# A change to a kernel

A Trainium2 kernel in Tile for eight cores. Each change is traced through the code before it is run; then its result is given, and at the end why.

## The inputs

From the reference program:

~~~python
kernel_name = 'mk_decoder_postln_d1_seqx_r4_14c534'
~~~

The reference program's inputs, by name, type and shape, before any split over the cores:

~~~text
x: bfloat16 [4, 512, 256]
ctx_1024: bfloat16 [4, 512, 256]
L0_attn_Wq: bfloat16 [256, 128]
L0_attn_Wk: bfloat16 [256, 128]
L0_attn_Wg1: bfloat16 [256, 16]
L0_attn_Wg2: bfloat16 [16, 128]
L0_attn_Wv: bfloat16 [256, 256]
L0_attn_Wg: bfloat16 [256, 256]
L0_attn_bg: bfloat16 [256]
L0_attn_Wo: bfloat16 [256, 256]
L0_xattn_W_q: bfloat16 [256, 256]
L0_xattn_W_k: bfloat16 [256, 256]
L0_xattn_W_v: bfloat16 [256, 256]
L0_xattn_W_o: bfloat16 [256, 256]
L0_xattn_b_o: bfloat16 [256]
L0_ffn_W_r: bfloat16 [256, 256]
L0_ffn_W_k: bfloat16 [256, 256]
L0_ffn_W_v: bfloat16 [256, 256]
L0_ffn_mu_r: bfloat16 [256]
L0_ffn_mu_k: bfloat16 [256]
~~~

## The kernel

This version passes the check below. Parts that the changes do not touch are left out, as marked.

~~~python
import numpy as np
import concourse.bass as bass
import concourse.tile as tile
from concourse import mybir
from concourse.libnrt import PhysicalAddress, get_dma_mask_from_physical, logical_to_physical_core_id
BF = mybir.dt.bfloat16
F32 = mybir.dt.float32
ACTF = mybir.ActivationFunctionType
ALU = mybir.AluOpType
AX = mybir.AxisListType
GROUPS = [list(range(8))]
def input_shard_spec():
    b = (("core_a", "core_b"), None, None)
    return {"x": b, "ctx_1024": b}
def _consts():
    p = np.arange(128)
    ident = np.eye(128)
    ones = np.ones((128, 128))
    ones128 = np.full((128, 128), 1.0 / 128.0)
    later = (p[:, None] > p[None, :]).astype(np.float64)
    ind = (p[:, None] // 8 == np.arange(16)[None, :]).astype(np.float64)
    bd = (p[:, None] // 8 == np.arange(256)[None, :] // 16).astype(np.float64)
    return np.concatenate([ident, ones, ones128, later, ind, bd], axis=1)
def _np_bf16(a):
    import ml_dtypes
    return np.ascontiguousarray(a).astype(ml_dtypes.bfloat16)
def kernel(tc: tile.TileContext, ins: dict, outs: list) -> None:
    nc = tc.nc
    out = outs[0]
    cst_d = nc.inline_tensor(_np_bf16(_consts()), name="cst_tab")
    qm = (np.arange(128)[:, None] // 16 == np.arange(8)[None, :]).astype(np.float64)
    qmask_d = nc.inline_tensor(_np_bf16(np.repeat(qm[:, :, None], 128, axis=2)), name="qmask_tab")
    core = np.zeros((8, 128, 1))
    core[1::2] = 1.0
    core_d = nc.inline_tensor(core.astype(np.float32), name="core_tab")
    from contextlib import ExitStack
    V, A, G = nc.vector, nc.scalar, nc.gpsimd
    mm = nc.tensor.matmul
    with ExitStack() as es:
        sb = es.enter_context(tc.sbuf_pool(name="sb", bufs=1))
        ps2 = es.enter_context(tc.psum_pool(name="ps2", bufs=2))
        ps = es.enter_context(tc.psum_pool(name="ps", bufs=3))
        psa = es.enter_context(tc.psum_pool(name="psa", bufs=1))
        def S(shape, dt, name):
            return sb.tile(shape, dt, name=name)
        def P2(shape, name, dt=F32):
            return ps2.tile(shape, dt, name=name, tag="big")
        def P1(shape, name, dt=F32):
            return ps.tile(shape, dt, name=name, tag="one")
        def PA(shape, name, dt=F32):
            return psa.tile(shape, dt, name=name, tag="av")
        es.enter_context(tc.manual_schedule())
        todo = []
        def at(t, fn, *a):
            todo.append((t, len(todo), fn, a))
        epsc = S([128, 1], F32, "epsc")
        eps8 = S([128, 1], F32, "eps8")
        c40 = S([128, 1], F32, "c40")
        zero = S([128, 128], BF, "zero")
# ... lines 60 to 66 stand in the diff
        V.memset(eps8[:], 8e-5)
        V.memset(c40[:], 40.0)
        V.memset(zero[:], 0.0)
        V.memset(recv[:], 0.0)
        x_d, c_d = ins["x"], ins["ctx_1024"]
        cst = S([128, 784], BF, "cst")
        xo = S([128, 2, 256], BF, "xo")
        xp = S([128, 2, 256], BF, "xp")
        ctx = S([128, 4, 256], BF, "ctx")
        flag = S([128, 1], F32, "flag")
        def wload(eng, name, cols, key):
            t = S([128, 2, cols], BF, name)
            eng.dma_start(out=t[:], in_=ins[key][:, :].rearrange("(n p) c -> p n c", p=128))
            return t
        def bload(eng, name, key):
            t = S([128, 256], BF, name)
            eng.dma_start(out=t[:], in_=ins[key][None, :].to_broadcast((128, 256)))
            return t
        wv = wload(nc.scalar, "wv", 256, "L0_attn_Wv")
        nc.scalar.dma_start(out=cst[:, 0:128], in_=cst_d[:, 0:128])
        nc.scalar.dma_start(out=wg1[:, :, 0:16], in_=ins["L0_attn_Wg1"][:, :].rearrange("(n p) c -> p n c", p=128))
        nc.scalar.dma_start(out=wg2[0:16, :], in_=ins["L0_attn_Wg2"][:, :])
        nc.scalar.preload_act_table_set("natural_log_exp_and_others")
        pid = nc.sync.partition_id()
        half = pid % 2
        nc.sync.dma_start(out=xo[:], in_=x_d[0, bass.ds(half * 256, 256), :].rearrange("(n p) c -> p n c", p=128))
        nc.sync.dma_start(out=xp[:], in_=x_d[0, 0:256, :].rearrange("(n p) c -> p n c", p=128))
        wk = wload(nc.sync, "wk", 128, "L0_attn_Wk")
        wq = wload(nc.sync, "wq", 128, "L0_attn_Wq")
        nc.sync.dma_start(out=flag[:], in_=core_d[bass.ds(pid, 1), :, :].rearrange("a p c -> p (a c)"))
        wg = wload(nc.sync, "wg", 256, "L0_attn_Wg")
        bg = bload(nc.sync, "bg", "L0_attn_bg")
        nc.sync.dma_start(out=ctx[:], in_=c_d[0].rearrange("(n p) c -> p n c", p=128))
        xwk = wload(nc.sync, "xwk", 256, "L0_xattn_W_k")
        xwv = wload(nc.sync, "xwv", 256, "L0_xattn_W_v")
        wo = wload(nc.sync, "wo", 256, "L0_attn_Wo")
        xwq = wload(nc.sync, "xwq", 256, "L0_xattn_W_q")
        bo = bload(nc.sync, "bo", "L0_xattn_b_o")
        xwo = wload(nc.sync, "xwo", 256, "L0_xattn_W_o")
        fwr = wload(nc.sync, "fwr", 256, "L0_ffn_W_r")
# ... lines 107 to 109 left out
        qmask = S([128, 8, 128], BF, "qmask")
        nc.gpsimd.dma_start(out=cst[:, 128:784], in_=cst_d[:, 128:784])
        with nc.allow_non_contiguous_dma(reason="256 two-byte values each"):
            nc.gpsimd.dma_start(out=mu[:, 0, :], in_=ins["L0_ffn_mu_r"].rearrange("(n p) -> p n", p=128))
            nc.gpsimd.dma_start(out=mu[:, 1, :], in_=ins["L0_ffn_mu_k"].rearrange("(n p) -> p n", p=128))
        nc.gpsimd.dma_start(out=qmask[:], in_=qmask_d[:, :, :])
        ident = cst[:, 0:128]
        ones = cst[:, 128:256]
# ... lines 118 to 120 left out
        bdm = cst[:, 528:784]
        va = S([128, 4, 16, 17], BF, "va")
        G.memset(va[:, :, :, 16:17], 1.0)
        def transpose(dst, src):
            nc.tensor.transpose(dst, src, ident)
        psum = {}
        def tsl(T):
            return slice(T * 128, (T + 1) * 128)
        def transposes(src, j, name):
            pt = psum[name] = P1([128, 2, 256], name, BF)
            for i in range(2):
                for c in range(2):
                    transpose(pt[:, c, i * 128 : (i + 1) * 128], src[:, j + i, c * 128 : (c + 1) * 128])
        wvc = S([128, 2, 256], BF, "wvc")
        wvm = S([128, 32], F32, "wvm")
        wvr = S([128, 2, 16, 16, 8], BF, "wvr")
        def head_means():
            V.tensor_reduce(wvm[:], wv[:].rearrange("p c (h v) -> p (c h) v", v=16), AX.X, ALU.add)
            V.tensor_scalar(wvm[:], wvm[:], 1.0 / 16.0, None, ALU.mult)
        def centre(c):
            V.tensor_tensor(
                wvc[:, c, :].rearrange("p (h v) -> p h v", v=16),
                wv[:, c, :].rearrange("p (h v) -> p h v", v=16),
                wvm[:, 16 * c : 16 * c + 16].unsqueeze(2).to_broadcast((128, 16, 16)),
                ALU.subtract,
            )
        def replicate(eng, c, b):
            eng.tensor_copy(
                out=wvr[:, c, 8 * b : 8 * b + 8],
                in_=wvc[:, c, :].rearrange("p (h v) -> p v h", v=16)[:, 8 * b : 8 * b + 8, :].unsqueeze(3).to_broadcast((128, 8, 16, 8)),
            )
        wg1T = S([128, 256], BF, "wg1T")
        wgg = S([128, 2, 128], BF, "wgg")
        def g1t():
            p = psum["g1"] = P1([128, 256], "g1p", BF)
            for c in range(2):
                transpose(p[:, c * 128 : (c + 1) * 128], wg1[:, c, :])
        def g12():
            p = psum["g12"] = P1([128, 2, 128], "ggp")
            for c in range(2):
                mm(p[:, c, :], lhsT=wg1T[:, c * 128 : (c + 1) * 128], rhs=wg2[:], start=True, stop=True)
        xoT = S([128, 2, 256], BF, "xoT")
        xpT = S([128, 2, 256], BF, "xpT")
        qkT = S([128, 2, 256], BF, "qkT")
        ga = S([128, 2, 128], F32, "ga")
# ... lines 166 to 182 stand in the diff
            G.memset(gz[:, :, 0:1], 0.0)
            G.tensor_copy(out=gz[:, :, 1:128], in_=g[:, 1, 1:128].unsqueeze(1).to_broadcast((128, 8, 127)))
        vrs = S([128, 2, 2, 8, 128], BF, "vrs")
        u = S([128, 2, 2, 8, 128], BF, "u")
        st = S([128, 2, 2, 8, 128], BF, "st")
        w = S([128, 2, 2, 8, 128], BF, "w")
        def values(name, T, b, j0=0, n=8):
            vr = psum[name] = P2([128, n, 128], name)
            for j in range(n):
                for c in range(2):
                    mm(vr[:, j, :], lhsT=wvr[:, c, 8 * b + j0 + j].rearrange("p h k -> p (h k)"), rhs=xoT[:, c, tsl(T)], start=c == 0, stop=c == 1)
        def vcopy(name, T, b):
            A.copy(out=vrs[:, T, b], in_=psum[name][:])
        def umul(eng, T, b, j0=0, n=8, name=None):
            src = psum[name][:] if name else vrs[:, T, b, j0 : j0 + n]
            eng.tensor_tensor(u[:, T, b, j0 : j0 + n], src, qkT[:, 0, tsl(T)].unsqueeze(1).to_broadcast((128, n, 128)), ALU.mult)
        def wmul(eng, T, b, j0=0, n=8):
            eng.tensor_tensor(w[:, T, b, j0 : j0 + n], st[:, T, b, j0 : j0 + n], qkT[:, 1, tsl(T)].unsqueeze(1).to_broadcast((128, n, 128)), ALU.mult)
        def scan(T, b, j, n=1):
            V.tensor_tensor_scan(
                st[:, T, b, j : j + n, :].rearrange("p j f -> p (j f)"),
                g[:, T, :] if n == 1 else gz[:, 0:n, :].rearrange("p j f -> p (j f)"),
                u[:, T, b, j : j + n, :].rearrange("p j f -> p (j f)"),
                0.0,
                ALU.mult,
                ALU.add,
            )
        def scans(T, b, j0, j1):
            for j in range(j0, j1):
                scan(T, b, j)
        at(2.6, head_means)
        at(3.5, centre, 0)
        at(3.5, g1t)
        at(3.9, lambda: V.tensor_copy(out=wg1T[:], in_=psum["g1"][:]))
        at(4.0, replicate, G, 0, 0)
        at(4.1, centre, 1)
        at(4.3, g12)
        at(4.45, replicate, V, 1, 0)
        at(4.5, transposes, xo, 0, "xoTp")
        at(5.0, lambda: V.tensor_copy(out=wgg[:], in_=psum["g12"][:]))
        at(5.0, replicate, G, 0, 1)
# ... lines 224 to 255 stand in the diff
        vt = S([128, 3, 256], BF, "vt")
        er = S([128, 3, 128], F32, "er")
        kt = S([128, 3, 128], BF, "kt")
        dec = S([128, 2, 128], F32, "dec")
        qd = S([128, 3, 128], BF, "qd")
        bds = S([128, 2, 256], BF, "bds")
        def tokens(name, w_, pool):
            p = psum[name] = pool([128, 3, 128], name)
            for i, (a, n) in enumerate(tm):
                for c in range(2):
                    mm(p[:, i, :], lhsT=(xoT, xpT)[a][:, c, tsl(n)], rhs=w_[:, c, :], start=c == 0, stop=c == 1)
        def tvalues(i):
            a, n = tm[i]
            p = psum["vp%d" % i] = P1([128, 256], "vp")
            for c in range(2):
                mm(p[:], lhsT=(xoT, xpT)[a][:, c, tsl(n)], rhs=wvc[:, c, :], start=c == 0, stop=c == 1)
        def tvcopy(i):
            p = psum["vp%d" % i]
            if tm[i][0]:
                A.activation(vt[:, i, :], p[:], ACTF.Copy, scale=flag[:])
            else:
                A.copy(out=vt[:, i, :], in_=p[:])
        def tgates_a():
            A.activation(gt[:], psum["kt"][:], ACTF.Abs)
            A.activation(gt[:], gt[:], ACTF.Exp, scale=-1.0)
            A.activation(gt[:], gt[:], ACTF.Ln, bias=1.0)
        def tgates_b():
            V.scalar_tensor_tensor(ltok[:], psum["kt"][:], 0.0, gt[:], ALU.min, ALU.subtract)
        def suffix():
            rp = psum["rp"] = P1([128, 3, 128], "rp")
            mm(rp[:, 0, :], lhsT=later, rhs=ltok[:, 0, :], start=True, stop=False)
            mm(rp[:, 0, :], lhsT=ones, rhs=ltok[:, 1, :], start=False, stop=True)
            mm(rp[:, 1, :], lhsT=later, rhs=ltok[:, 1, :], start=True, stop=True)
            mm(rp[:, 2, :], lhsT=later, rhs=ltok[:, 2, :], start=True, stop=True)
        def states():
            stp = psum["st"] = P1([128, 2, 256], "stp")
            mm(stp[:, 0, :], lhsT=kt[:, 0, :], rhs=vt[:, 0, :], start=True, stop=False)
            mm(stp[:, 0, :], lhsT=kt[:, 1, :], rhs=vt[:, 1, :], start=False, stop=True)
            mm(stp[:, 1, :], lhsT=kt[:, 2, :], rhs=vt[:, 2, :], start=True, stop=True)
        def decay(T):
            V.tensor_tensor_scan(dec[:, T, :], g[:, T, :], zero[:], 1.0, ALU.mult, ALU.add)
# ... lines 297 to 328 stand in the diff
        def gate_mm(T):
            zp = psum["z"] = P1([128, 256], "zp")
            for c in range(2):
                mm(zp[:], lhsT=xoT[:, c, tsl(T)], rhs=wg[:, c, :], start=c == 0, stop=False)
            mm(zp[:], lhsT=ones128, rhs=bg[:], start=False, stop=True)
        def gate_a(T):
            A.activation(zc[:, T, :], psum["z"][:], ACTF.Relu, bias=c40[:])
            A.activation(ez[:, T, :], zc[:, T, :], ACTF.Exp, scale=-1.0, bias=c40[:])
        def gate_b(T):
            A.activation(ez[:, T, :], ez[:, T, :], ACTF.Ln, bias=1.0)
# ... lines 339 to 352 stand in the diff
        qbds = S([128, 2, 2, 8, 128], BF, "qbds")
        mvs, rss = {}, {}
        def ln_stats(yp, name):
            st6 = S([128, 6], F32, name + "6")
            mvs[name] = S([128, 2], F32, name + "mv")
            V.bn_stats(out=st6[:], in_=yp)
            V.bn_aggr(out=mvs[name][:], in_=st6[:])
        def ln_rs(name):
            rs = rss[name] = S([128, 1], F32, name + "rs")
            A.activation(rs[:], mvs[name][:, 1:2], ACTF.Ln, bias=epsc[:])
            A.activation(rs[:], rs[:], ACTF.Exp, scale=-0.5)
        def ln_out(yp, name, dst):
            V.tensor_scalar(dst, yp, mvs[name][:, 0:1], rss[name][:], ALU.subtract, ALU.mult)
        def transpose_tile(src, name):
            pt = psum[name] = P1([128, 2, 128], name, BF)
            for c in range(2):
                transpose(pt[:, c, :], src[:, c * 128 : (c + 1) * 128])
        sqs = S([128, 2, 256], F32, "sqs")
        ss = S([128, 2, 16], F32, "ss")
        ogs = S([128, 2, 256], F32, "ogs")
        ogn = S([128, 2, 256], BF, "ogn")
        ogT = S([128, 2, 2, 128], BF, "ogT")
        x1T = S([128, 2, 2, 128], BF, "x1T")
        qs = S([128, 2, 2, 128], BF, "qs")
        def o_mm(T):
            op = psum["o%d" % T] = P1([128, 256], "op")
            opv = op[:].rearrange("p (h v) -> p h v", v=16)
            mm(op[:], lhsT=qd[:, T, :], rhs=bds[:, T, :], start=True, stop=False, skip_group_check=True)
            if T == 1:
                mm(op[:], lhsT=qd[:, 2, :], rhs=bds[:, 0, :], start=False, stop=False, skip_group_check=True)
            for b in range(2):
                for j in range(8):
                    mm(opv[:, :, 8 * b + j], lhsT=w[:, T, b, j, :], rhs=ind, start=False, stop=True, skip_group_check=True)
        def o_sq(T):
            op = psum["o%d" % T]
            A.activation(sqs[:, T, :], op[:], ACTF.Square)
        def o_sum(T):
            V.tensor_reduce(ss[:, T, :], sqs[:, T, :].rearrange("p (h v) -> p h v", v=16), AX.X, ALU.add)
            V.tensor_tensor(ogs[:, T, :], psum["o%d" % T][:], gate[:, T, :], ALU.mult)
        def o_rs(T):
            A.activation(ss[:, T, :], ss[:, T, :], ACTF.Ln, scale=1.0 / 16.0, bias=eps8[:])
            A.activation(ss[:, T, :], ss[:, T, :], ACTF.Exp, scale=-0.5)
        def o_norm(T):
            V.tensor_tensor(
                ogn[:, T, :].rearrange("p (h v) -> p h v", v=16),
                ogs[:, T, :].rearrange("p (h v) -> p h v", v=16),
                ss[:, T, :].unsqueeze(2).to_broadcast((128, 16, 16)),
                ALU.mult,
            )
        def y1_mm(T):
            yp = psum["y1%d" % T] = P1([128, 256], "y1")
            mm(yp[:], lhsT=ident, rhs=xo[:, T, :], start=True, stop=False)
            for c in range(2):
                mm(yp[:], lhsT=ogT[:, T, c, :], rhs=wo[:, c, :], start=False, stop=c == 1)
        def q_mm(T):
            qp = psum["q%d" % T] = P1([128, 2, 128], "qp")
            for d in range(2):
                for c in range(2):
                    mm(qp[:, d, :], lhsT=xwq[:, c, d * 128 : (d + 1) * 128], rhs=x1T[:, T, c, :], start=c == 0, stop=c == 1)
        def q_bd(T, d):
            V.tensor_tensor(qbds[:, T, d], qmask[:], qs[:, T, d, :].unsqueeze(1).to_broadcast((128, 8, 128)), ALU.mult)
        def evac(copy, dst, name):
            copy(out=dst, in_=psum[name][:])
        def tail(T, copy, times):
            n = "t%d" % T
            steps = [
                (o_mm, T),
                (o_sq, T),
                (o_sum, T),
                (o_rs, T),
                (o_norm, T),
                (transpose_tile, ogn[:, T, :], n + "og"),
                (evac, copy, ogT[:, T], n + "og"),
                (y1_mm, T),
                (lambda: ln_stats(psum["y1%d" % T][:], n + "l1"),),
                (ln_rs, n + "l1"),
                (lambda: ln_out(psum["y1%d" % T][:], n + "l1", x1s[:, T, :]),),
                (transpose_tile, x1s[:, T, :], n + "x1"),
                (evac, copy, x1T[:, T], n + "x1"),
                (q_mm, T),
                (evac, copy, qs[:, T], "q%d" % T),
                (q_bd, T, 0),
                (q_bd, T, 1),
            ]
# ... lines 437 to 451 stand in the diff
            p = psum["kc"] = P1([128, 512], "kcp")
            for c in range(2):
                mm(p[:], lhsT=xwk[:, c, d * 128 : (d + 1) * 128], rhs=ctxT[:, c, :], start=c == 0, stop=c == 1)
        def vc_mm(k):
            p = psum["vc%d" % k] = P1([128, 256], "vcp")
            for c in range(2):
                mm(p[:], lhsT=ctxT[:, c, k * 128 : (k + 1) * 128], rhs=xwv[:, c, :], start=c == 0, stop=c == 1)
# ... lines 459 to 473 stand in the diff
        wvT = S([128, 2, 256], BF, "wvT")
        fT = S([128, 2, 2, 256], BF, "fT")
        def mu_prep():
            G.tensor_copy(out=muf[:], in_=mu[:])
            G.tensor_scalar(omu[:], muf[:], -1.0, 1.0, ALU.mult, ALU.add)
        def f_tr(i, wf):
            pt = psum["f%d" % i] = P1([128, 2, 256], "fwt", BF)
            for d in range(2):
                for c in range(2):
                    transpose(pt[:, c, d * 128 : (d + 1) * 128], wf[:, d, c * 128 : (c + 1) * 128])
        def f_scale(i):
# ... lines 485 to 493 stand in the diff
                at(t + 0.7, f_scale, i)
        units = [(T, d, k) for T in (1, 0) for d in range(2) for k in range(4)]
        pts = {}
        def scores(n):
            T, d, k = units[n]
            scp = psum["s%d" % n] = P2([128, 8, 128], "scp")
            for hh in range(2):
                mm(scp[:, 4 * hh : 4 * hh + 4, :], lhsT=kcT[:, d, k * 128 : (k + 1) * 128], rhs=qbds[:, T, d, 4 * hh : 4 * hh + 4, :], start=True, stop=True)
        def expo(n):
            pts[n] = sb.tile([128, 8, 128], BF, name="pt", tag="pt", bufs=4)
            A.activation(pts[n][:], psum["s%d" % n][:], ACTF.Exp, scale=0.25)
        def av(n):
            T, d, k = units[n]
            if d + k == 0:
# ... lines 508 to 520 stand in the diff
        def a_norm(T):
            avp = psum["av%d" % T]
            V.reciprocal(rc[:, T, :], avp[:, :, 16])
            V.tensor_tensor(at_[:, T, :].rearrange("p (h v) -> p h v", v=16), avp[:, :, 0:16], rc[:, T, :].unsqueeze(2).to_broadcast((128, 16, 16)), ALU.mult)
        def y2_a(T):
            y2 = psum["y2%d" % T] = P1([128, 256], "y2")
            mm(y2[:], lhsT=ident, rhs=x1s[:, T, :], start=True, stop=False)
            mm(y2[:], lhsT=ones128, rhs=bo[:], start=False, stop=False)
        def y2_b(T):
            for c in range(2):
                mm(psum["y2%d" % T][:], lhsT=atT[:, T, c, :], rhs=xwo[:, c, :], start=False, stop=c == 1)
        def finish(T, times):
            n = "t%d" % T
            steps = [
                (a_norm, T),
                (transpose_tile, at_[:, T, :], n + "at"),
                (evac, V.tensor_copy, atT[:, T], n + "at"),
                (y2_a, T),
                (y2_b, T),
                (lambda: ln_stats(psum["y2%d" % T][:], n + "l2"),),
                (ln_rs, n + "l2"),
                (lambda: ln_out(psum["y2%d" % T][:], n + "l2", x2[:, T, :]),),
                (transpose_tile, x2[:, T, :], n + "x2"),
                (evac, V.tensor_copy, x2T[:, :, 1 + T * 128 : 129 + T * 128], n + "x2"),
            ]
# ... lines 546 to 555 stand in the diff
        y3 = S([128, 2, 256], F32, "y3")
# ... lines 557 to 585 stand in the diff
            V.tensor_tensor(y3[:, T, :], psum["fo%d" % T][:], er_[:, T, :], ALU.mult)
# ... lines 587 to 624 stand in the diff
        def send(arm, to, dst, src, sem):
            me = phys(arm, arm.logical % 8)
            pa = PhysicalAddress.from_phys(phys(arm, to), node_id=arm.node_id_4)
            cc.remote_dma(dst, src, remote_sem=sem, pid=pa.pnc, routing_id=pa.rid, dma_engine_mask=get_dma_mask_from_physical(me, phys(arm, to)))
        def incs(arm, senders, to):
            return sum(get_dma_mask_from_physical(phys(arm, r), phys(arm, to)).bit_count() for r in senders)
        ov = out[:, :, :].rearrange("b (h t p) c -> t p (b h) c", h=2, p=128)
        def exchange_last():
            G.tensor_copy(out=lastc[:], in_=x2T[:, :, 256])
            for arm in tc.SwitchCoreId([mybir.EngineType.Pool]):
                r = arm.logical % 8
                if r % 2 == 0:
                    send(arm, r + 1, recv[:], lastc[:], cc.sems[0])
                else:
                    cc.wait_inc(cc.sems[0], incs(arm, [r - 1], r), acquire=[recv[:]])
        def gather(T):
# ... lines 641 to 654 stand in the diff
~~~

## The check

Each version is built for the chip and then run in the instruction-level simulator with its race detector on. The run must end, and the outputs must be finite and agree with the reference within bounds. A version can fail by a data race, a semaphore race, a deadlock, NaN or inf, wrong values, a read of memory that it has not written, or a refusal by the build. The simulator fills memory that was never written with NaN and refuses most reads of bytes that still belong to an earlier tile. Tile gives a tile its slot at its first write; tiles of one tag take their slots in the order in which the code first writes them, while other ready work may be reordered; a deadlock over slots is found when the kernel is built.

## Change 1, to the kernel above

~~~diff
--- before.py
+++ after.py
@@ -60,7 +60,7 @@
         wg1 = S([128, 2, 128], BF, "wg1")
         wg2 = S([128, 128], BF, "wg2")
         recv = S([128, 2], BF, "recv")
-        every = S([128, 2, 8, 256], BF, "every")
+        every = [S([128, 8, 256], BF, f"every{T}") for T in range(2)]
         V.memset(wg1[:], 0.0)
         V.memset(wg2[:], 0.0)
         V.memset(epsc[:], 1e-5)
@@ -166,17 +166,19 @@
         lown = S([128, 2, 128], F32, "lown")
         g = S([128, 2, 128], F32, "g")
         gz = S([128, 8, 128], F32, "gz")
-        def lanes(name, w_):
-            p = psum[name] = P1([128, 256], name)
-            for c in range(2):
-                mm(p[:], lhsT=w_[:, c, :], rhs=xoT[:, c, :], start=c == 0, stop=c == 1)
+        def lanes(name, w_, T):
+            p = psum[name, T] = P1([128, 128], name)
+            for c in range(2):
+                mm(p[:], lhsT=w_[:, c, :], rhs=xoT[:, c, tsl(T)], start=c == 0, stop=c == 1)
+        def lcopy(name, i, T):
+            A.copy(out=qkT[:, i, tsl(T)], in_=psum[name, T][:])
         def gates_a(T):
-            A.activation(ga[:, T, :], psum["kg"][:, tsl(T)], ACTF.Abs)
+            A.activation(ga[:, T, :], psum["kg", T][:], ACTF.Abs)
             A.activation(ga[:, T, :], ga[:, T, :], ACTF.Exp, scale=-1.0)
         def gates_b(T):
             A.activation(ga[:, T, :], ga[:, T, :], ACTF.Ln, bias=1.0)
         def gates_c(T):
-            V.scalar_tensor_tensor(lown[:, T, :], psum["kg"][:, tsl(T)], 0.0, ga[:, T, :], ALU.min, ALU.subtract)
+            V.scalar_tensor_tensor(lown[:, T, :], psum["kg", T][:], 0.0, ga[:, T, :], ALU.min, ALU.subtract)
         def gates_d(T):
             A.activation(g[:, T, :], lown[:, T, :], ACTF.Exp, scale=1.0 / 16.0)
         def gates_rep():
@@ -224,32 +226,32 @@
         at(5.1, transposes, xp, 0, "xpTp")
         at(5.15, lambda: A.copy(out=xoT[:, :, 128:256], in_=psum["xoTp"][:, :, 128:256]))
         at(5.4, lambda: V.tensor_copy(out=xoT[:, :, 0:128], in_=psum["xoTp"][:, :, 0:128]))
-        at(5.5, lambda: A.copy(out=xpT[:], in_=psum["xpTp"][:]))
-        at(5.6, replicate, V, 1, 1)
-        at(5.7, lanes, "kg", wgg)
-        at(6.1, lanes, "k", wk)
-        at(6.3, gates_a, 1)
-        at(6.6, values, "vr10a", 1, 0, 0, 4)
-        at(6.9, lambda: A.copy(out=qkT[:, 0, :], in_=psum["k"][:]))
-        at(7.1, gates_b, 1)
-        at(7.4, gates_c, 1)
-        at(7.6, umul, V, 1, 0, 0, 4, "vr10a")
-        at(7.7, gates_d, 1)
-        at(8.1, values, "vr10b", 1, 0, 4, 4)
-        at(8.2, gates_rep)
-        at(8.3, scans, 1, 0, 0, 4)
-        at(9.7, umul, V, 1, 0, 4, 4, "vr10b")
-        at(10.6, scans, 1, 0, 4, 8)
-        at(9.0, values, "vr11", 1, 1)
-        at(10.4, vcopy, "vr11", 1, 1)
-        at(11.0, lanes, "q", wq)
-        at(11.6, lambda: A.copy(out=qkT[:, 1, :], in_=psum["q"][:]))
-        at(11.4, umul, G, 1, 1, 4, 4)
-        at(12.0, umul, V, 1, 1, 0, 4)
-        at(12.6, wmul, G, 1, 0)
-        at(13.0, scan, 1, 1, 0, 4)
-        at(14.5, scan, 1, 1, 4, 4)
-        at(16.2, wmul, V, 1, 1)
+        at(5.45, lambda: V.tensor_copy(out=xpT[:], in_=psum["xpTp"][:]))
+        at(5.6, lanes, "kg", wgg, 1)
+        at(5.7, lanes, "k", wk, 1)
+        at(5.8, replicate, V, 1, 1)
+        at(5.85, values, "vr10a", 1, 0, 0, 4)
+        at(5.9, gates_a, 1)
+        at(6.4, lcopy, "k", 0, 1)
+        at(6.5, gates_b, 1)
+        at(6.9, gates_c, 1)
+        at(7.0, umul, V, 1, 0, 0, 4, "vr10a")
+        at(7.1, gates_d, 1)
+        at(7.3, values, "vr10b", 1, 0, 4, 4)
+        at(7.5, gates_rep)
+        at(7.8, scans, 1, 0, 0, 4)
+        at(8.9, umul, V, 1, 0, 4, 4, "vr10b")
+        at(9.7, scans, 1, 0, 4, 8)
+        at(8.2, values, "vr11", 1, 1)
+        at(9.1, vcopy, "vr11", 1, 1)
+        at(10.0, lanes, "q", wq, 1)
+        at(10.6, lcopy, "q", 1, 1)
+        at(10.4, umul, G, 1, 1, 4, 4)
+        at(11.1, umul, V, 1, 1, 0, 4)
+        at(11.6, wmul, G, 1, 0)
+        at(12.0, scan, 1, 1, 0, 4)
+        at(14.0, scan, 1, 1, 4, 4)
+        at(15.5, wmul, V, 1, 1)
         tm = [(1, 0), (1, 1), (0, 0)]
         gt = S([128, 3, 128], F32, "gt")
         ltok = S([128, 3, 128], BF, "ltok")
@@ -297,32 +299,37 @@
         def qdecay():
             G.tensor_tensor(qd[:, 0:2, :], dec[:], qkT[:, 1, :].rearrange("p (t f) -> p t f", t=2), ALU.mult)
             G.tensor_scalar(qd[:, 2, :], qd[:, 1, :], dec[:, 0, 127:128], None, ALU.mult)
-        at(7.5, tokens, "kt", wgg, P1)
-        at(8.2, tgates_a)
-        at(9.65, tgates_b)
-        at(10.3, suffix)
-        at(10.8, tokens, "kp", wk, PA)
-        at(11.1, lambda: A.activation(er[:], psum["rp"][:], ACTF.Exp, scale=1.0 / 16.0))
+        at(6.9, tokens, "kt", wgg, P1)
+        at(7.6, tgates_a)
+        at(8.85, tgates_b)
+        at(9.2, suffix)
+        at(9.6, tokens, "kp", wk, PA)
+        at(10.2, lambda: A.activation(er[:], psum["rp"][:], ACTF.Exp, scale=1.0 / 16.0))
         for i in range(3):
-            at(11.3 + i * 0.3, tvalues, i)
-            at(11.9 + i * 0.4, tvcopy, i)
-        at(12.5, lambda: V.tensor_tensor(kt[:], psum["kp"][:], er[:], ALU.mult))
-        at(13.3, states)
-        at(14.3, lambda: V.tensor_tensor(bds[:], psum["st"][:], bdm.unsqueeze(1).to_broadcast((128, 2, 256)), ALU.mult))
-        at(12.9, gates_a, 0)
-        at(13.3, gates_b, 0)
-        at(13.7, gates_c, 0)
-        at(13.8, gates_d, 0)
-        at(14.2, decay, 1)
-        at(14.4, decay, 0)
-        at(14.7, qdecay)
-        at(13.0, values, "vr00", 0, 0)
-        at(14.1, vcopy, "vr00", 0, 0)
-        at(14.0, values, "vr01", 0, 1)
-        at(15.0, vcopy, "vr01", 0, 1)
-        at(15.8, umul, G, 0, 0, 0, 4)
-        at(16.9, umul, G, 0, 0, 4, 4)
-        at(18.0, umul, G, 0, 1)
+            at(10.3 + i * 0.3, tvalues, i)
+            at(10.8 + i * 0.4, tvcopy, i)
+        at(11.3, lambda: V.tensor_tensor(kt[:], psum["kp"][:], er[:], ALU.mult))
+        at(12.2, states)
+        at(13.2, lambda: V.tensor_tensor(bds[:], psum["st"][:], bdm.unsqueeze(1).to_broadcast((128, 2, 256)), ALU.mult))
+        at(11.3, lanes, "kg", wgg, 0)
+        at(11.4, lanes, "k", wk, 0)
+        at(11.5, lanes, "q", wq, 0)
+        at(11.9, gates_a, 0)
+        at(12.3, gates_b, 0)
+        at(12.35, lcopy, "k", 0, 0)
+        at(12.36, lcopy, "q", 1, 0)
+        at(12.7, gates_c, 0)
+        at(12.8, gates_d, 0)
+        at(13.2, decay, 1)
+        at(13.4, decay, 0)
+        at(13.7, qdecay)
+        at(12.3, values, "vr00", 0, 0)
+        at(14.3, vcopy, "vr00", 0, 0)
+        at(13.5, values, "vr01", 0, 1)
+        at(15.2, vcopy, "vr01", 0, 1)
+        at(15.2, umul, G, 0, 0, 0, 4)
+        at(16.3, umul, G, 0, 0, 4, 4)
+        at(17.4, umul, G, 0, 1)
         ez = S([128, 2, 256], F32, "ez")
         zc = S([128, 2, 256], F32, "zc")
         gate = S([128, 2, 256], F32, "gate")
@@ -339,14 +346,14 @@
             A.activation(ez[:, T, :], ez[:, T, :], ACTF.Exp, scale=-1.0)
         def gate_out(T):
             V.scalar_tensor_tensor(gate[:, T, :], zc[:, T, :], 40.0, ez[:, T, :], ALU.subtract, ALU.mult)
-        at(15.0, gate_mm, 1)
-        at(15.9, gate_a, 1)
-        at(16.8, gate_b, 1)
-        at(17.6, gate_out, 1)
-        at(19.7, gate_mm, 0)
-        at(20.2, gate_a, 0)
-        at(21.0, gate_b, 0)
-        at(24.3, gate_out, 0)
+        at(12.2, gate_mm, 1)
+        at(12.9, gate_a, 1)
+        at(13.7, gate_b, 1)
+        at(15.45, gate_out, 1)
+        at(18.9, gate_mm, 0)
+        at(21.0, gate_a, 0)
+        at(23.0, gate_b, 0)
+        at(24.5, gate_out, 0)
         x2 = S([128, 2, 256], BF, "x2")
         x2T = S([128, 2, 260], BF, "x2T")
         x1s = S([128, 2, 256], BF, "x1s")
@@ -437,15 +444,15 @@
             assert len(steps) == len(times)
             for t, (fn, *a) in zip(times, steps):
                 at(t, fn, *a)
-        tail(1, A.copy, [17.0, 17.6, 18.0, 18.5, 18.95, 19.5, 19.8, 20.2, 20.8, 21.5, 22.0, 22.6, 23.0, 23.4, 24.0, 24.4, 25.0])
-        at(16.95, scans, 0, 0, 0, 3)
-        at(19.3, scans, 0, 0, 3, 7)
-        at(21.25, scan, 0, 0, 7)
-        at(21.3, scan, 0, 1, 0)
-        at(21.35, wmul, G, 0, 0)
-        at(22.5, scans, 0, 1, 1, 7)
-        at(25.6, scan, 0, 1, 7)
-        at(25.9, wmul, V, 0, 1)
+        tail(1, A.copy, [16.1, 16.7, 17.1, 17.6, 18.0, 18.5, 18.8, 19.1, 19.8, 20.4, 20.9, 21.5, 21.9, 22.2, 22.8, 23.1, 23.7])
+        at(16.0, scans, 0, 0, 0, 3)
+        at(18.3, scans, 0, 0, 3, 7)
+        at(20.2, scan, 0, 0, 7)
+        at(20.25, scan, 0, 1, 0)
+        at(20.25, wmul, G, 0, 0)
+        at(21.3, scans, 0, 1, 1, 6)
+        at(24.3, scans, 0, 1, 6, 8)
+        at(24.4, wmul, V, 0, 1)
         ctxT = S([128, 2, 512], BF, "ctxT")
         kcT = S([128, 2, 512], BF, "kcT")
         def kc_mm(d):
@@ -459,15 +466,14 @@
         def vc_copy(k):
             A.copy(out=va[:, k, :, 0:16], in_=psum["vc%d" % k][:].rearrange("p (h v) -> p h v", v=16))
         for i, j in enumerate((0, 2)):
-            at(17.55 + i * 0.4, transposes, ctx, j, "ctxTp%d" % i)
-            at(17.9 + i * 0.9, lambda j=j, i=i: A.copy(out=ctxT[:, :, j * 128 : (j + 2) * 128], in_=psum["ctxTp%d" % i][:]))
+            at(14.6 + i * 0.1, transposes, ctx, j, "ctxTp%d" % i)
+            at(15.9 + i * 0.1, lambda j=j, i=i: A.copy(out=ctxT[:, :, j * 128 : (j + 2) * 128], in_=psum["ctxTp%d" % i][:]))
         for d in range(2):
-            at(20.7 + d * 1.1, kc_mm, d)
-            at(21.8 + d * 0.3, lambda d=d: A.copy(out=kcT[:, d, :], in_=psum["kc"][:]))
+            at((16.5, 17.5)[d], kc_mm, d)
+            at((17.2, 18.2)[d], lambda d=d: A.copy(out=kcT[:, d, :], in_=psum["kc"][:]))
         for k in range(4):
-            t = (22.7, 23.2, 24.3, 24.9)[k]
-            at(t, vc_mm, k)
-            at(t + 0.5, vc_copy, k)
+            at((17.9, 18.55, 19.4, 20.3)[k], vc_mm, k)
+            at((18.3, 19.2, 19.9, 20.5)[k], vc_copy, k)
         muf = S([128, 2, 2], F32, "muf")
         omu = S([128, 2, 2], F32, "omu")
         wmix = S([128, 2, 2, 2, 256], BF, "wmix")
@@ -485,9 +491,9 @@
             for c in range(2):
                 G.tensor_scalar(wmix[:, i, 0, c, :], fT[:, i, c, :], muf[:, i, c : c + 1], None, ALU.mult)
                 G.tensor_scalar(wmix[:, i, 1, c, :], fT[:, i, c, :], omu[:, i, c : c + 1], None, ALU.mult)
-        at(25.0, mu_prep)
+        at(24.0, mu_prep)
         for i, wf in ((0, fwr), (1, fwk), (2, fwv)):
-            t = (29.0, 31.0, 32.9)[i]
+            t = (28.0, 29.5, 31.0)[i]
             at(t, f_tr, i, wf)
             at(t + 0.3, evac, V.tensor_copy, fT[:, i] if i < 2 else wvT[:], "f%d" % i)
             if i < 2:
@@ -508,13 +514,98 @@
                 psum["av%d" % T] = PA([128, 16, 17], "av")
             for h in range(8):
                 mm(psum["av%d" % T][:, 8 * d + h, :], lhsT=pts[n][:, h, :], rhs=va[:, k, 8 * d + h, :], start=d + k + h == 0, stop=k == 3, skip_group_check=True)
-        E1, E0 = 26.1, 36.5
+        E1, E0 = 25.0, 34.5
         for n in range(16):
             t = E1 + 0.95 * n if n < 8 else E0 + 0.95 * (n - 8)
             at(t, expo, n)
             at(t - 0.9, scores, n)
             at(t + 0.95, av, n)
-        tail(0, V.tensor_copy, [26.6, 27.3, 27.6, 28.9, 29.2, 29.7, 30.0, 30.1, 30.8, 31.8, 32.2, 32.7, 33.0, 33.2, 33.8, 34.2, 34.9])
+        tail(0, V.tensor_copy, [25.7, 26.3, 26.6, 27.2, 27.6, 28.1, 28.4, 28.7, 29.3, 29.8, 30.3, 30.9, 31.2, 31.4, 32.0, 32.4, 33.0])
+        mbd = S([128, 2, 8, 16], BF, "mbd")
+        pq = S([128, 2, 512], BF, "pq")
+        nmax = S([128, 1], BF, "nmax")
+        safe_f = S([1, 1], F32, "safe_f")
+        safe = S([1, 1], mybir.dt.int32, "safe")
+        reg = {}
+        def m_mm():
+            p = psum["m"] = P1([128, 2, 8, 16], "mq")
+            for d in range(2):
+                for c in range(2):
+                    blk = xwq[:, c, d * 128 : (d + 1) * 128]
+                    mm(p[:, d].rearrange("p h v -> p (h v)"), lhsT=blk, rhs=blk, start=c == 0, stop=c == 1)
+        def m_mask():
+            V.tensor_tensor(mbd[:], psum["m"][:], qmask[:, :, 0:16].unsqueeze(1).to_broadcast((128, 2, 8, 16)), ALU.mult)
+        def kn_mm(d):
+            p = psum["kn"] = P1([128, 512], "kn")
+            mm(p[:], lhsT=mbd[:, d].rearrange("p h v -> p (h v)"), rhs=kcT[:, d, :], start=True, stop=True)
+        def kn_mul(d):
+            V.tensor_tensor(pq[:, d, :], psum["kn"][:], kcT[:, d, :], ALU.mult)
+        def kn_sum():
+            p = psum["n2"] = P1([128, 4, 2, 8], "n2")
+            for k in range(4):
+                for d in range(2):
+                    mm(p[:, k, d, :], lhsT=pq[:, d, k * 128 : (k + 1) * 128], rhs=qmask[:, :, 0], start=True, stop=True)
+        def kn_max():
+            V.tensor_reduce(nmax[:], psum["n2"][:].rearrange("p k d h -> p (k d h)"), AX.X, ALU.max)
+        def kn_t():
+            p = psum["nt"] = P1([1, 128], "nt")
+            mm(p[:], lhsT=nmax[:], rhs=ident, start=True, stop=True)
+        def kn_cmp():
+            V.tensor_reduce(safe_f[:], psum["nt"][:], AX.X, ALU.max)
+            V.tensor_scalar(safe[:], safe_f[:], 324.0, None, ALU.is_le)
+        ENG = (mybir.EngineType.PE, mybir.EngineType.Activation, mybir.EngineType.DVE)
+        def kn_load():
+            reg["safe"] = nc.values_load(safe[0:1, 0:1], engines=ENG, min_val=0, max_val=1, skip_runtime_bounds_check_because="a comparison's result")
+        at(26.4, m_mm)
+        at(27.25, m_mask)
+        at(27.4, kn_mm, 0)
+        at(28.2, kn_mul, 0)
+        at(28.9, kn_mm, 1)
+        at(29.8, kn_mul, 1)
+        at(30.5, kn_sum)
+        at(30.7, kn_max)
+        at(31.3, kn_t)
+        at(31.6, kn_cmp)
+        at(32.5, kn_load)
+        negm = S([128, 128], BF, "negm")
+        negmT = S([128, 128], BF, "negmT")
+        mrow = S([128, 16], F32, "mrow")
+        mbk = S([128, 2, 8, 128], BF, "mbk")
+        def exact(T):
+            pool = P1 if T else P2
+            for d in range(2):
+                for h in range(8):
+                    p = pool([128, 512], "qk")
+                    mm(p[:], lhsT=qbds[:, T, d, h, :], rhs=kcT[:, d, :], start=True, stop=True)
+                    V.tensor_reduce(mrow[:, 8 * d + h : 8 * d + h + 1], p[:], AX.X, ALU.max)
+            V.memset(negm[:], 0.0)
+            V.tensor_scalar(negm[:, 0:16], mrow[:], -1.0, None, ALU.mult)
+            p = pool([128, 128], "nm", BF)
+            transpose(p[:], negm[:])
+            V.tensor_copy(out=negmT[:], in_=p[:])
+            for d in range(2):
+                V.tensor_tensor(
+                    mbk[:, d],
+                    negmT[:].unsqueeze(1).to_broadcast((128, 8, 128)),
+                    ident[:, 8 * d : 8 * d + 8].unsqueeze(2).to_broadcast((128, 8, 128)),
+                    ALU.mult,
+                )
+            for d in range(2):
+                for k in range(4):
+                    for hh in range(2):
+                        p = pool([128, 4, 128], "sx")
+                        mm(p[:], lhsT=kcT[:, d, k * 128 : (k + 1) * 128], rhs=qbds[:, T, d, 4 * hh : 4 * hh + 4, :], start=True, stop=False)
+                        mm(p[:], lhsT=ones, rhs=mbk[:, d, 4 * hh : 4 * hh + 4, :], start=False, stop=True)
+                        pt = sb.tile([128, 4, 128], BF, name="px", tag="px", bufs=2)
+                        A.activation(pt[:], p[:], ACTF.Exp, scale=0.25)
+                        for h in range(4):
+                            hd = 8 * d + 4 * hh + h
+                            mm(psum["av%d" % T][:, hd, :], lhsT=pt[:, h, :], rhs=va[:, k, hd, :], start=d + k + hh + h == 0, stop=k == 3, skip_group_check=True)
+        def guard(T):
+            with tc.If(reg["safe"] == 0, preferred_fallthrough_block=False):
+                exact(T)
+        at(E0 - 0.3, guard, 1)
+        at(E0 + 0.95 * 8 + 0.25, guard, 0)
         at_ = S([128, 2, 256], BF, "at")
         atT = S([128, 2, 2, 128], BF, "atT")
         rc = S([128, 2, 16], F32, "rc")
@@ -546,10 +637,10 @@
             assert len(steps) == len(times)
             for t, (fn, *a) in zip(times, steps):
                 at(t, fn, *a)
-        finish(1, [35.0, 36.8, 37.1, 37.2, 37.6, 38.2, 38.9, 39.4, 40.0, 40.3])
+        finish(1, [34.3, 35.0, 35.3, 35.4, 36.0, 36.5, 37.2, 37.7, 38.2, 38.5])
         E = E0 + 0.95 * 8
         finish(0, [E + 0.5, E + 1.2, E + 1.5, E - 0.4, E + 1.7, E + 2.3, E + 3.0, E + 3.4, E + 4.0, E + 4.3])
-        x3 = S([128, 2, 256], BF, "x3")
+        x3 = [S([128, 256], BF, f"x3{T}") for T in range(2)]
         er_ = S([128, 2, 256], F32, "er_")
         kr = S([128, 2, 2, 128], BF, "kr")
         ka = S([128, 2, 2, 128], BF, "ka")
@@ -557,29 +648,30 @@
         def cols(T, i, lo=0, hi=128):
             return slice(1 - i + T * 128 + lo, 1 - i + T * 128 + hi)
         def f_tiles(T, pool):
-            psum["fr%d" % T] = pool([128, 512], "frk")
+            psum["r%d" % T] = pool([128, 256], "fr")
+            psum["k%d" % T] = pool([128, 2, 128], "fk")
         def r_mm(T, i, start):
-            p = psum["fr%d" % T]
-            for c in range(2):
-                mm(p[:, 0:256], lhsT=x2T[:, c, cols(T, i)], rhs=wmix[:, 0, i, c, :], start=start and c == 0, stop=i == 1, skip_group_check=True)
+            p = psum["r%d" % T]
+            for c in range(2):
+                mm(p[:], lhsT=x2T[:, c, cols(T, i)], rhs=wmix[:, 0, i, c, :], start=start and c == 0, stop=i == 1, skip_group_check=True)
         def k_mm(T, i, lo, hi, start=False):
-            p = psum["fr%d" % T][:, 256:512].rearrange("p (d f) -> p d f", d=2)
+            p = psum["k%d" % T]
             for d in range(2):
                 for c in range(2):
                     mm(p[:, d, lo:hi], lhsT=wmix[:, 1, i, c, d * 128 : (d + 1) * 128], rhs=x2T[:, c, cols(T, i, lo, hi)], start=start and d + c == 0, stop=i == 1, skip_group_check=True)
         def f_relu(T):
-            A.activation(kr[:, T].rearrange("p d f -> p (d f)"), psum["fr%d" % T][:, 256:512], ACTF.Relu)
+            A.activation(kr[:, T], psum["k%d" % T][:], ACTF.Relu)
         def f_square(T):
             V.tensor_tensor(ka[:, T], kr[:, T], kr[:, T], ALU.mult)
         def sig_a(T):
-            A.activation(er_[:, T, :], psum["fr%d" % T][:, 0:256], ACTF.Exp, scale=-1.0)
+            A.activation(er_[:, T, :], psum["r%d" % T][:], ACTF.Exp, scale=-1.0)
         def sig_b(T):
             V.tensor_scalar(er_[:, T, :], er_[:, T, :], 1e18, 1.0, ALU.min, ALU.add)
         def sig_c(T):
             A.activation(er_[:, T, :], er_[:, T, :], ACTF.Ln)
             A.activation(er_[:, T, :], er_[:, T, :], ACTF.Exp, scale=-1.0)
         def o3_mm(T):
-            fp = psum["fo%d" % T] = P1([128, 256], "fo")
+            fp = psum["fo%d" % T] = (PA if T else P1)([128, 256], "fo")
             for d in range(2):
                 mm(fp[:], lhsT=ka[:, T, d, :], rhs=wvT[:, d, :], start=d == 0, stop=d == 1)
         def y3_a(T):
@@ -587,38 +679,38 @@
             V.tensor_tensor(y3[:, T, :], y3[:, T, :], x2[:, T, :], ALU.add)
             ln_stats(y3[:, T, :], "t%dl3" % T)
         def y3_b(T):
-            ln_out(y3[:, T, :], "t%dl3" % T, x3[:, T, :])
-        at(42.0, f_tiles, 1, P1)
-        at(42.0, r_mm, 1, 0, True)
-        at(42.5, k_mm, 1, 0, 0, 128)
-        at(43.0, k_mm, 1, 1, 1, 128)
+            ln_out(y3[:, T, :], "t%dl3" % T, x3[T][:])
+        at(39.0, f_tiles, 1, P1)
+        at(39.0, r_mm, 1, 0, True)
+        at(39.5, k_mm, 1, 0, 0, 128, True)
+        at(40.0, k_mm, 1, 1, 1, 128)
         F = E + 4.6
         at(F - 0.5, lambda: V.tensor_copy(out=x2T[:, :, 0], in_=recv[:]))
-        at(F, f_tiles, 0, P2)
-        at(F, r_mm, 0, 0, True)
-        at(F + 0.2, r_mm, 0, 1, False)
-        at(F + 0.4, k_mm, 0, 0, 0, 128)
+        at(F, k_mm, 1, 1, 0, 1)
+        at(F + 0.1, r_mm, 1, 1, False)
+        at(F + 0.2, f_tiles, 0, P2)
+        at(F + 0.3, r_mm, 0, 0, True)
+        at(F + 0.4, r_mm, 0, 1, False)
+        at(F + 0.5, k_mm, 0, 0, 0, 128, True)
         at(F + 0.6, k_mm, 0, 1, 0, 128)
-        at(F + 0.8, k_mm, 1, 1, 0, 1)
-        at(F + 0.9, r_mm, 1, 1, False)
-        at(F + 0.95, sig_a, 0)
-        at(F + 1.3, sig_b, 0)
-        at(F + 1.8, f_relu, 0)
-        at(F + 1.9, f_relu, 1)
-        at(F + 2.0, sig_c, 0)
-        at(F + 2.0, f_square, 0)
-        at(F + 2.2, f_square, 1)
-        at(F + 2.3, o3_mm, 0)
-        at(F + 2.5, o3_mm, 1)
-        at(F + 2.6, sig_a, 1)
-        at(F + 2.7, sig_b, 1)
-        at(F + 2.8, sig_c, 1)
-        at(F + 3.1, y3_a, 0)
-        at(F + 4.0, y3_a, 1)
+        at(F + 0.4, f_relu, 1)
+        at(F + 0.5, f_square, 1)
+        at(F + 0.7, sig_a, 1)
+        at(F + 0.8, sig_b, 1)
+        at(F + 0.9, sig_a, 0)
+        at(F + 0.95, sig_b, 0)
+        at(F + 1.0, sig_c, 1)
+        at(F + 1.3, o3_mm, 1)
+        at(F + 2.0, f_relu, 0)
+        at(F + 2.2, f_square, 0)
+        at(F + 2.3, sig_c, 0)
+        at(F + 2.4, y3_a, 1)
+        at(F + 2.5, o3_mm, 0)
+        at(F + 3.0, ln_rs, "t1l3")
+        at(F + 3.1, y3_b, 1)
+        at(F + 3.2, y3_a, 0)
         at(F + 4.2, ln_rs, "t0l3")
         at(F + 4.5, y3_b, 0)
-        at(F + 5.2, ln_rs, "t1l3")
-        at(F + 5.5, y3_b, 1)
         lastc = S([128, 2], BF, "lastc")
         def phys(arm, r):
             return logical_to_physical_core_id(arm.logical - arm.logical % 8 + r, arm.node_id_4)
@@ -641,14 +733,14 @@
             for arm in tc.SwitchCoreId([mybir.EngineType.Pool, mybir.EngineType.SP]):
                 r = arm.logical % 8
                 if r:
-                    send(arm, 0, every[:, T, r, :], x3[:, T, :], cc.sems[1 + T])
+                    send(arm, 0, every[T][:, r, :], x3[T][:], cc.sems[1 + T])
                 else:
-                    nc.sync.dma_start(out=ov[T, :, 0, :], in_=x3[:, T, :])
-                    cc.wait_inc(cc.sems[1 + T], incs(arm, range(1, 8), 0), acquire=[every[:, T]])
-                    nc.sync.dma_start(out=ov[T, :, 1:8, :], in_=every[:, T, 1:8, :])
-        at(41.0, exchange_last)
-        at(F + 6.0, gather, 0)
-        at(F + 6.1, gather, 1)
-        cc = es.enter_context(tc.collective(replica_groups=GROUPS, shared_outs=[recv[:], every[:]], sems=3))
+                    nc.sync.dma_start(out=ov[T, :, 0, :], in_=x3[T][:])
+                    cc.wait_inc(cc.sems[1 + T], incs(arm, range(1, 8), 0), acquire=[every[T][:]])
+                    nc.sync.dma_start(out=ov[T, :, 1:8, :], in_=every[T][:, 1:8, :])
+        at(38.7, exchange_last)
+        at(F + 4.6, gather, 1)
+        at(F + 6.1, gather, 0)
+        cc = es.enter_context(tc.collective(replica_groups=GROUPS, shared_outs=[recv[:], every[0][:], every[1][:]], sems=3))
         for t, i, fn, a in sorted(todo, key=lambda e: e[:2]):
             fn(*a)
~~~

### Trace

1. Hunks in order.
- `every` becomes two tiles of [128,8,256] BF, one per T; total bytes unchanged.
- `lanes` takes T: one [128,128] F32 tile of tag "one" per T. `lcopy` evacuates to `qkT`; the gates read `psum["kg", T]`.
- Times of the T=1 front end, tokens, states and gates move; `lanes` for T=0 runs at 11.3 to 11.5.
- Times of tail(1), the ctx transposes, kc, vc and f_tr move.
- E0 becomes 34.5. A guard is added: m, kn, n2 and nt tiles (tag "one"), `values_load`, and `exact(T)` inside `tc.If`, with P1 for T=1 and P2 for T=0.
- finish(1) moves; `x3` is split in two.
- `f_tiles` now makes two tiles, "fr" and "fk", where there was one [128,512] "frk". T=1 takes P1, T=0 takes P2. `fo1` comes from PA.
- F-phase times move; gathers swap order; `shared_outs` lists three buffers.

2. Split `every` and `x3`. `send(arm, 0, every[T][:, r, :], x3[T][:], cc.sems[1 + T])` writes slot r of its own T; the receiver waits with `acquire=[every[T][:]]` and then reads `every[T][:, 1:8, :]`. Is any unwritten slot read? Slot 0 is not read, and slots 1 to 7 come from ranks 1 to 7. Each T has its own semaphore, sems[1] and sems[2]. `y3_b` writes x3[1] at F+3.1 and x3[0] at F+4.5, before the gathers at F+4.6 and F+6.1. This closes.

3. `lanes` per T. Does every read of `qkT` have a writer? The T=1 halves come from `lcopy` at 6.4 and 10.6, before umul at 7.0 and wmul at 11.6. The T=0 halves come at 12.35 and 12.36, before `qdecay` at 13.7, which reads all of `qkT[:, 1, :]`. `gates_a, 0` at 11.9 follows the kg product for T=0 at 11.3. Names and halves match.

4. Ring "one", three slots, early part. At 10.3 to 10.9 the tiles q1, vp0, vp1 and vp2 appear; q1 is read out at 10.6 and vp0 at 10.8, so three slots suffice. At 11.3, 11.4 and 11.5 come kg0, k0 and q0; vp1 leaves at 11.2 and vp2 at 11.6. q0 waits for a ScalarE copy that depends only on vp2, already computed. `states` at 12.2 finds kg0, k0 and q0 live; k0 leaves by `lcopy` at 12.35, which needs nothing behind `states`. The wait resolves; it is a delay, not a cycle.

5. The PSUM total. "big" holds [128,8,128] F32, 4 KiB, two banks, times 2 = 4 banks. "one" has largest tile 2 KiB, times 3 = 3 banks. "av" needs 16·17·4 = 1088 bytes, one bank. The sum is 8 banks, the limit the Trainium skill gives under PSUM. No fourth slot for "one" is available, and `bufs=3` is unchanged.

6. The guard. `exact(1)` at 34.2 uses P1. Are slots free there? tail(0) ends with its q evacuation at 32.0, the f_tr evacuations end at 31.3, and nt is read at 31.6. All three are free. av(7) at 32.6 precedes it, and `a_norm` for T=1 at 34.3 follows. `exact(0)` at 42.35 uses P2, where the last scp is read by expo(15) at 41.15. `safe` is written by `kn_cmp` at 31.6 and loaded at 32.5. `mbd` comes from `m_mm` at 26.4, masked at 27.25; kcT is complete by 18.2. VectorE and ScalarE read PSUM, each VectorE instruction with one PSUM input, so operands are legal. Whether the builder objects to a bf16 output for a max reduction is not shown by the printed lines; a max rounds once and accumulates nothing.

7. Now the F phase. With E0 = 34.5: E = 34.5 + 7.6 = 42.1 and F = 46.7. First writes of tag "one" after finish(1) has evacuated its last tile (transpose 38.2, copy 38.5):
- 39.0 `r_mm, 1, 0, True` first writes r1 ("fr").
- 39.5 `k_mm, 1, 0, 0, 128, True` first writes k1 ("fk").
- 41.7 (E − 0.4) `y2_a` for T=0 first writes y20.
- 43.3 (E + 1.2) `transpose_tile, at_[:, T, :]` for T=0 first writes t0at.

Can any of the first three be released before the fourth is written?

8. r1. Its accesses continue: `at(F + 0.1, r_mm, 1, 1, False)` at 46.8 writes it and `sig_a, 1` at 47.4 reads it. The product at 46.8 reads `x2T[:, c, cols(1, 1)]`, which is columns 128 to 255. Column 128 is written by finish(0)'s last evacuation, `x2T[:, :, 1 + T * 128 : 129 + T * 128]` with T=0, columns 1 to 128, at 46.4. So r1 cannot leave before finish(0) ends.

9. k1. `at(F, k_mm, 1, 1, 0, 1)` at 46.7 reads column 128 also, since `cols(1, 1, 0, 1)` is 128:129, and `f_relu, 1` at 47.1 reads k1. Again this lies after finish(0).

10. y20. `y2_b` at 43.8 adds the product with `lhsT=atT[:, T, c, :]`, then `ln_stats` and `ln_out` read it at 44.4 and 45.5. `atT[:, 0]` is written by the evacuation of t0at at 43.6. So y20 cannot leave before t0at has been written and read.

11. The question is then whether t0at has a slot. Held: r1, k1, y20, three of three. t0at needs one of them freed. y20 waits for t0at directly. r1 and k1 wait for x2T column 128, which needs `ln_out` of y20, which needs `y2_b`, which needs t0at. The cycle is closed on every path. Could the scheduler escape by letting t0at go before y20? Tiles of one tag are first written in code order, and y20 comes at 41.7 against 43.3. PE would also be queued at the transpose.

12. Cross-check against the old code: "frk" took one slot for T=1 at 42.0, with y20 and the transpose the other two, exactly three. The new split needs four. T=0's pair goes to P2 and does not matter; `fo1` from PA also comes later. The time stamps do not help, since they only order the work.

13. Remaining F-phase places. Two "big" slots for T=0: both tiles are written after 46.9, with scp and `exact(0)` done, so they fit. `fo1` takes the av slot after `a_norm` of T=0 at 42.6. In k1, `start` clears the bank's bits and is now given only on the first product into a bank of its own, which agrees with the PSUM rule of the Trainium skill on zero regions. `x2T[:, :, 0]` gets `recv` at 46.2. No other fault appears.

14. Weighing: the slot cycle in step 11 holds on every schedule and is found while the kernel is built, before any value is computed. A builder refusal over the new guard instructions would be met earlier, but no printed line supports one. The forecast is a deadlock over the slots of tag "one", at the first write of the T=0 transpose of `at_`.

Verdict before the run: it deadlocks (chance of passing: 4 in 100).

### Result

The version deadlocked.

~~~text
concourse.bass_interp.DeadlockException: Deadlock detected!
Tile t0at_1842 (needed by I-1843, InstMatmult from kernel.py::125) is waiting for a slot of tag 'one' of pool 'ps' (bufs=3); all of that tag's slots are held by fk_1582, fr_1581, y2_1629.
If the tiles on a line above must be live at the same time, raise bufs= for their tag or give some of them another tag.
Core 0, ins I-1844, InstMatmult from kernel.py::125 deadlocked waiting for instruction I-1843, InstMatmult from kernel.py::125 to start in instruction I-1844
Core 0, ins I-1845, InstTensorCopy from kernel.py::422 deadlocked waiting for instruction I-1844, InstMatmult from kernel.py::125 to complete in instruction I-1845
Core 0, ins I-1845, InstTensorCopy from kernel.py::422 deadlocked waiting for instruction I-1843, InstMatmult from kernel.py::125 to complete in instruction I-1845
Core 0, ins I-1846, InstMatmult from kernel.py::622 deadlocked waiting for instruction I-1845, InstTensorCopy from kernel.py::422 to complete in instruction I-1846
Core 0, ins I-1846, InstMatmult from kernel.py::622 deadlocked waiting for instruction I-1844, InstMatmult from kernel.py::125 to start in instruction I-1846
Core 0, ins I-1847, InstMatmult from kernel.py::622 deadlocked waiting for instruction I-1845, InstTensorCopy from kernel.py::422 to complete in instruction I-1847
Core 0, ins I-1847, InstMatmult from kernel.py::622 deadlocked waiting for instruction I-1846, InstMatmult from kernel.py::622 to start in instruction I-1847
Core 0, ins I-1850, InstBNStats from kernel.py::365 deadlocked waiting for instruction I-1847, InstMatmult from kernel.py::622 to complete in instruction I-1850
Core 0, ins I-1850, InstBNStats from kernel.py::365 deadlocked waiting for instruction I-1845, InstTensorCopy from kernel.py::422 to start in instruction I-1850
Core 0, ins I-1851, InstBNStatsAggregate from kernel.py::366 deadlocked waiting for instruction I-
~~~

## Trying a fix

Steps 7 to 11 of the trace found this: `t0at_1842` waits in tag 'one' (bufs=3) behind `fk_1582`, `fr_1581` and `y2_1629`. A repair that keeps all four tiles in the three slots of tag 'one' must free one holder without `t0at`. Only `y2_1629` can be written later: moving `y2_a` for T=0 behind the copy of `t0at` keeps both early T=1 products.

~~~diff
--- before.py
+++ after.py
@@ -640,5 +640,5 @@
         finish(1, [34.3, 35.0, 35.3, 35.4, 36.0, 36.5, 37.2, 37.7, 38.2, 38.5])
         E = E0 + 0.95 * 8
-        finish(0, [E + 0.5, E + 1.2, E + 1.5, E - 0.4, E + 1.7, E + 2.3, E + 3.0, E + 3.4, E + 4.0, E + 4.3])
+        finish(0, [E + 0.5, E + 1.2, E + 1.5, E + 1.6, E + 1.7, E + 2.3, E + 3.0, E + 3.4, E + 4.0, E + 4.3])
         x3 = [S([128, 256], BF, f"x3{T}") for T in range(2)]
         er_ = S([128, 2, 256], F32, "er_")
~~~

With `fr` and `fk` held, the third slot serves `t0at`, then `y2` after the copy into `atT`, then the transpose of `x2` after `ln_out`. Each holder leaves without its successor, and column 128 of `x2T` releases the T=1 pair. `fo` for T=0 comes later still. The same two products start the `y2` group before `y2_b`. The remaining risk is a fault in the new guard or the exchange that the build never reached. Chance of passing: 85 in 100.

The patched version passed the check.

The run confirms that the order closes the cycle in the build and that the version passes the check; it was not run on a chip. The patch cures the fault and keeps the split pair. It gives up the head start of the two `y2_a` products for T=0. The cause's "Only `y2_1629` can be written later" is false: the T=1 `k_mm` calls at 39.5 and 40.0 could instead follow the `x2` transpose of `finish(0)`.

## Why change 1 failed

The rule stands under "The check": a tile gets its slot at its first write, and tiles of one tag are first written in code order. With `bufs=3`, no tile may wait behind three holders that all need it. Before the change both T=1 halves shared one [128, 512] tile "frk", so with the tiles of `y2_a` and the transpose of `at_` the tag needed exactly three slots.

On a chip. The build stops while the instructions are being ordered, so no program exists and nothing reaches a chip.

The trace in hindsight. The forecast of the trace was right, and steps 7 to 11 decided it. Step 8's "So r1 cannot leave before finish(0) ends" and step 9's column 128:129 recount correctly, as do F = 46.7 and the eight banks of step 5.

Step 4 is false where it says "At 10.3 to 10.9 the tiles q1, vp0, vp1 and vp2 appear": q1 is first written by `lanes` at 10.0, and only vp0 to vp2 fall at 10.3, 10.6 and 10.9. Its conclusion is untouched.

Step 5 takes 1088 bytes as the need of "av", but `tokens, "kp", wk, PA` puts a [128, 3, 128] F32 tile of 1536 bytes under that tag. That is still one bank, so the sum stands. Step 6's "tail(0) ends with its q evacuation at 32.0" is inexact: `q_bd` follows at 32.4 and 33.0, but it reads only SBUF, so the slots are free as the step says.

The patched version keeps the guard, so its pass settles step 6's doubt about the bf16 output of the max reduction as far as the check goes.

To carry over. When a change splits one tile of a slot-limited tag into two, list the tiles of that tag still live at each later first write, and follow what each holder's last access waits for; here a pair held across `finish(0)`, together with an early `y2`, left no slot for its transpose.
